# Masked cross-attention, projection, layer norms and gated feed-forward over sixteen sequences

A Trainium2 kernel in Tile, and a series of changes to it. Each change is traced through the code, then its result is given.

The kernel works through four blocks of four sequences: `keys` and `queries` make K, V and Q, `scores`, `flip` and `values` do the softmax attention, and the generators in `Stream` put the next block's matmuls, or in the last block the first projection rounds, between them. `O_round` multiplies pairs of attention outputs by `wo` with seven half-size products, `settle` applies the second layer norm, and `FFN` runs each 4-by-2 block product with 26 products from `PRODUCTS`, whose operands are blocks and sums kept in `Left` and `Right`. Large SBUF tiles share 44 slots of the tag `unit`, 512-wide results share 14 slots of `tmp`, and matmul outputs use the eight PSUM banks. The matmul engine is scheduled by hand in program order; on the other engines the framework orders work by data dependence and gives a tile its slot at its first write.

## The inputs

The reference program's inputs, by name, type and shape:

~~~text
x: float32 [16, 128, 1024]
ctx_4096: float32 [16, 128, 1024]
mask_SxS2_bk0: bool [128, 128]
L0_xattn_w_q: float32 [1024, 1024]
L0_xattn_w_k: float32 [256, 1024]
L0_xattn_w_v: float32 [256, 1024]
L0_xattn_w_out: float32 [1024, 1024]
L0_ffn_w12: float32 [2048, 1024]
L0_ffn_b12: float32 [2048]
L0_ffn_w3: float32 [1024, 1024]
L0_ffn_b3: float32 [1024]
~~~

## The kernel

This version passes the check below.

~~~python
from collections import deque
from contextlib import ExitStack
import concourse.bass as bass
import concourse.tile as tile
from concourse import mybir
from concourse.bass import ds, ts
from concourse.masks import make_identity
from concourse._compat import with_exitstack
F32 = mybir.dt.float32
U8 = mybir.dt.uint8
AF = mybir.ActivationFunctionType
ALU = mybir.AluOpType
AX = mybir.AxisListType
PSUM = bass.MemoryType.PSUM
P = 128
D = 1024
KC = D // P
HC = KC // 2
B = 16
S = 128
G = 8
GH = 2
GL = 4
HPG = 4
DH = 32
KV = G * DH
BLK = 4
NBLK = B // BLK
TOK = BLK * S
QSCALE = 1.0 / DH**0.5
FMIN = -3.4028234663852886e38
EPS = 1e-5
M = 1024
NUNIT = 44
NTMP = 14
LEFT = [
    (6, "-", 7), (8, "+", 10), (13, "+", 15), (4, "+", 5), (0, "+", 19), (2, "+", 6), (21, "-", 7),
    (9, "+", 11), (23, "+", 22), (1, "+", 20), (2, "+", 10), (8, "+", 26), (7, "+", 18), (19, "-", 27),
    (12, "+", 13), (0, "+", 4), (28, "-", 31), (3, "+", 23), (14, "+", 21), (30, "+", 34), (8, "+", 30),
    (1, "+", 33), (3, "-", 36), (11, "+", 38), (7, "+", 15), (8, "+", 12), (14, "-", 18), (26, "+", 42),
]
LEFT_DUE = [0, 1, 3, 4, 4, 5, 5, 6, 6, 7, 9, 9, 10, 13, 14, 16, 16, 17, 18, 18, 19, 20, 21, 21, 22, 24, 25, 25]
RIGHT = [
    (5, "+", 7), (0, "-", 1), (9, "-", 2), (7, "-", 6), (5, "+", 11), (4, "-", 12), (9, "-", 4), (2, "-", 0),
    (8, "-", 15), (11, "-", 3), (2, "+", 17), (5, "+", 14), (0, "-", 4), (3, "-", 7), (21, "-", 20),
    (6, "-", 15), (3, "+", 10), (1, "-", 21),
]
PRODUCTS = [
    (16, 5, 3, 22), (17, 4, 1, 24), (0, 1, 4, 21), (18, 8, 7, 18), (20, 10, 4, 13), (22, 12, 6, 19),
    (24, 11, 3, 11), (25, 2, 12, 0), (21, 13, 6, 10), (27, 14, 2, 23), (28, 16, 10, 14), (9, 18, 1, 4),
    (26, 19, 9, 16), (29, 9, 2, 9), (30, 20, 8, 17), (3, 6, 5, 20), (32, 15, 0, 25), (33, 17, 5, 15),
    (35, 4, 11, None), (36, 22, 8, 12), (37, 3, 5, 1), (39, 21, 8, 8), (40, 23, 11, 6), (5, 24, 0, 3),
    (41, 25, 7, None), (43, 5, 7, 7),
]
NEGATIVE = {23, 13, 11, 9, 8}
TERMS = {
    16: [(23, 1)], 14: [(18, -1)], 11: [(19, 1)], 10: [(14, 1)], 9: [(13, -1), (24, -1)], 8: [(15, -1)],
    7: [(12, 1), (16, -1)], 6: [(10, -1), (17, 1)], 5: [(8, 1), (11, -1), (16, 1)], 4: [(8, 1)],
    3: [(13, 1), (14, 1), (22, 1)], 2: [(9, -1), (10, 1), (25, 1)], 1: [(11, 1), (21, 1)], 0: [(9, 1), (20, 1)],
}
NBLOCK, NPROD, LEAD = 8, 26, 10
class Stream:
    def __init__(self):
        self.work, self.debt = deque(), 0.0
    def add(self, *gens):
        self.work.extend(gens)
    def run(self, cost):
        self.debt += cost
        while self.work and self.debt > 0:
            try:
                self.debt -= next(self.work[0])
            except StopIteration:
                self.work.popleft()
        if not self.work:
            self.debt = 0.0
    def finish(self):
        while self.work:
            self.run(1e9)
@with_exitstack
def xattn_ffn_kernel(
    ctx: ExitStack,
    tc: tile.TileContext,
    x: bass.AP,
    xT: bass.AP,
    ctxT: bass.AP,
    mask: bass.AP,
    wkv: bass.AP,
    wq: bass.AP,
    wo: bass.AP,
    w12: bass.AP,
    b12: bass.AP,
    w3: bass.AP,
    b3: bass.AP,
    out: bass.AP,
):
    nc = tc.nc
    ctx.enter_context(tc.manual_schedule(engines={mybir.EngineType.PE}))
    const = ctx.enter_context(tc.tile_pool(name="const", bufs=1))
    units = ctx.enter_context(tc.tile_pool(name="units", bufs=NUNIT))
    temps = ctx.enter_context(tc.tile_pool(name="temps", bufs=NTMP))
    small = ctx.enter_context(tc.tile_pool(name="small", bufs=8))
    psum = ctx.enter_context(tc.tile_pool(name="psum", bufs=8, space=PSUM))
    def unit(shape, name):
        return units.tile([P, *shape], F32, tag="unit", name=name)
    def temp(shape, name):
        return temps.tile([P, *shape], F32, tag="tmp", name=name)
    def bank(name):
        return psum.tile([P, 512], F32, tag="ps", name=name)
    ident = const.tile([P, P], F32, tag="ident", name="ident")
    make_identity(nc, ident)
    fmin = const.tile([P, 1], F32, tag="fmin", name="fmin")
    nc.gpsimd.memset(fmin, FMIN)
    eps = const.tile([P, 1], F32, tag="eps", name="eps")
    nc.gpsimd.memset(eps, EPS)
    drop = const.tile([P, S], U8, tag="drop", name="drop")
    b12_sb = const.tile([P, 2 * KC], F32, tag="b12", name="b12_sb")
    def load(src, shape, name):
        t = unit(shape, name)
        nc.sync.dma_start(t, src)
        return t
    def chain(ps, pairs, cost=0.87, start=True, stop=True):
        for i, (lhsT, rhs) in enumerate(pairs):
            nc.tensor.matmul(
                ps, lhsT, rhs, start=start and i == 0, stop=stop and i == len(pairs) - 1,
                skip_group_check=True,
            )
            yield cost
    def mean_var(xt, dst, name):
        st = small.tile([P, 2, nc.vector.BN_STATS_DIM], F32, tag="st", name=f"st_{name}")
        for h in range(2):
            nc.vector.bn_stats(st[:, h, :], xt[:, ts(h, 512)])
        mv = small.tile([P, 2], F32, tag="mv", name=f"mv_{name}")
        nc.vector.bn_aggr(mv, st)
        nc.vector.tensor_copy(dst, mv)
    def inv_std(mr):
        nc.scalar.activation(mr[:, 1, :], mr[:, 1, :], AF.Sqrt, bias=eps)
        nc.vector.reciprocal(mr[:, 1, :], mr[:, 1, :])
    def weight_sums(Bs, name, eng):
        (B11, B12), (B21, B22) = Bs
        T1, T2, T4 = ([unit([2, 512], f"{name}_T{i}_{h}") for h in range(2)] for i in (1, 2, 4))
        for t, a, b in ((T1, B12, B11), (T2, B22, T1), (B12, B22, B12), (T4, B21, T2)):
            for h in range(2):
                eng.tensor_sub(t[h], a[h], b[h])
        return {1: B11, 2: B21, 3: B22, 4: T4, 5: T1, 6: T2, 7: B12}
    def left_sums(As, name, eng):
        (A11, A12), (A21, A22) = As
        Sm = [unit([2, HC, P], f"{name}_S{i}") for i in range(2)]
        S1, S2, S3, S4 = Sm[0][:, 0], Sm[0][:, 1], Sm[1][:, 0], Sm[1][:, 1]
        eng.tensor_add(S1, A21, A22)
        eng.tensor_sub(S2, S1, A11)
        eng.tensor_sub(S3, A11, A21)
        eng.tensor_sub(S4, A12, S2)
        return {1: A11, 2: A12, 3: S4, 4: A22, 5: S1, 6: S2, 7: S3}
    def product(A, R, i):
        return [(A[i][:, c, :], R[i][c // 2][:, c % 2, :]) for c in range(HC)]
    def seven(A, R, name, done):
        b1 = bank(f"{name}_b1")
        yield from chain(b1, product(A, R, 1), stop=False)
        p1 = temp([512], f"{name}_p1")
        nc.scalar.copy(p1, b1)
        b6 = bank(f"{name}_b6")
        yield from chain(b6, product(A, R, 6))
        u1 = temp([512], f"{name}_u1")
        nc.vector.tensor_add(u1, b6, p1)
        b5 = bank(f"{name}_b5")
        yield from chain(b5, product(A, R, 5), stop=False)
        u3 = temp([512], f"{name}_u3")
        nc.vector.tensor_add(u3, b5, u1)
        yield from chain(b1, product(A, R, 2), start=False)
        done((0, 0), None, b1)
        b7 = bank(f"{name}_b7")
        yield from chain(b7, product(A, R, 7), stop=False)
        done((1, 1), u3, b7)
        yield from chain(b5, product(A, R, 3), start=False)
        done((0, 1), u1, b5)
        yield from chain(b7, product(A, R, 4), start=False)
        done((1, 0), u1, b7)
    def put(eng, out, a, op, b):
        (eng.tensor_add if op == "+" else eng.tensor_sub)(out, a, b)
    class Right:
        def __init__(self, block, name):
            self.v, self.block, self.name = {}, block, name
            self.order = []
            for r in (r for _, r, _, _ in PRODUCTS):
                self.need(r)
        def need(self, r):
            if r in self.order:
                return
            if r >= NBLOCK:
                a, _, b = RIGHT[r - NBLOCK]
                self.need(a)
                self.need(b)
            self.order.append(r)
        def advance(self, count):
            for r in self.order[len(self.v) : max(count, 0)]:
                if r < NBLOCK:
                    self.v[r] = self.block(*divmod(r, 2))
                    continue
                a, op, b = RIGHT[r - NBLOCK]
                self.v[r] = unit([2, 512], f"{self.name}_R{r}")
                put(nc.vector, self.v[r], self.v[a], op, self.v[b])
    class Left:
        def __init__(self, blocks, name):
            self.v, self.name = list(blocks), name
        def advance(self, due):
            while (i := len(self.v) - 16) < len(LEFT) and LEFT_DUE[i] <= due:
                if i % 4 == 0:
                    self.group = unit([4, 2, P], f"{self.name}_L{i // 4}")
                a, op, b = LEFT[i]
                t = self.group[:, i % 4]
                put(nc.gpsimd, t, self.v[a], op, self.v[b])
                self.v.append(t)
    def bilinear(A, R, name, hook, finish=None, direct=None):
        sign = {n: -1 if n in NEGATIVE else 1 for _, _, _, n in PRODUCTS if n is not None}
        left = {n: len(TERMS.get(n, ())) + (n in sign) for n in {*sign, *TERMS}}
        banks, have = {}, {}
        def term(n, t, s, psum=False, own=False):
            left[n] -= 1
            if direct is not None and n < NBLOCK:
                direct(n, t, s, psum, left[n] == 0)
                return
            if n not in have:
                have[n] = (t, s, own)
                return
            (a, sa, keep), b, sb = have.pop(n), t, s
            out = a if keep else temp([512], f"{name}_n{n}")
            if sa == sb:
                nc.vector.tensor_add(out, b, a)
            elif sa > 0:
                nc.vector.tensor_sub(out, a, b)
            else:
                nc.vector.tensor_sub(out, b, a)
            have[n] = (out, sa if sa == sb else 1, True)
            if left[n] == 0:
                value(n, *have.pop(n)[:2])
        def value(n, t, s):
            if n < NBLOCK:
                finish(n, t)
            for m, terms in TERMS.items():
                for k, e in terms:
                    if k == n:
                        term(m, t, s * e)
        def evict(n, ps):
            if n in TERMS and (n in have or (direct is not None and n < NBLOCK)):
                term(n, ps, sign[n], psum=True)
                return
            t = temp([512], f"{name}_c{n}")
            nc.scalar.copy(t, ps)
            if n in TERMS:
                term(n, t, sign[n], own=True)
            else:
                value(n, t, sign[n])
        for i, (l, r, k, n) in enumerate(PRODUCTS):
            start = k not in banks
            if start:
                banks[k] = bank(f"{name}_b{k}")
            stop = not any(k == p[2] for p in PRODUCTS[i + 1 :])
            yield from chain(banks[k], [(A.v[l][:, c, :], R.v[r][:, c, :]) for c in range(2)], start=start, stop=stop)
            if n is not None and (n in TERMS or any(n == m for t in TERMS.values() for m, _ in t)):
                evict(n, banks[k])
            hook(i)
    blocks = [{} for _ in range(NBLK)]
    def load_ctx(b):
        blocks[b]["ctx"] = [load(ctxT[b, q // 2][:, ts(q % 2, 2), :], [2, TOK], f"ctx_{b}_{q}") for q in range(4)]
    def load_x(b):
        blk = blocks[b]
        blk["xs"] = [load(x[BLK * b + t], [D], f"xs_{b}_{t}") for t in range(BLK)]
        blk["xT"] = [load(xT[b, q // 2][:, ts(q % 2, 2), :], [2, TOK], f"xT_{b}_{q}") for q in range(4)]
        blk["mr"] = small.tile([P, 2, BLK], F32, tag="mra", name=f"mr_a{b}")
    def stats(b, t):
        blk = blocks[b]
        mean_var(blk["xs"][t], blk["mr"][:, :, t], f"a{b}_{t}")
    def spread(b):
        blk = blocks[b]
        mr = blk["mr"]
        inv_std(mr)
        there = tc.dram_tile([2, BLK, P], F32, name=f"mr_dram_{b}")
        nc.sync.dma_start(there.rearrange("k t p -> p k t"), mr)
        blk["mrb"] = []
        for k in range(2):
            t = temp([TOK], f"mrb_{b}_{k}")
            nc.sync.dma_start(t, there[k].rearrange("t p -> (t p)").partition_broadcast(P))
            blk["mrb"].append(t)
    def make_pick():
        n = 2 * BLK
        pick = unit([n, P], "pick")[:n]
        nc.vector.tensor_copy(pick, ident[:n, :n].unsqueeze(2).to_broadcast([n, n, P]))
        return pick
    def spread_by_PE(b, pick):
        blk = blocks[b]
        mr = blk["mr"]
        inv_std(mr)
        n = 2 * BLK
        pt = bank(f"mrt_{b}")
        nc.tensor.transpose(pt[:n, :P], mr.rearrange("p k t -> p (k t)"), ident)
        rows = temp([P], f"rows_{b}")[:n]
        nc.vector.tensor_copy(rows, pt[:n, :P])
        blk["mrb"] = []
        for k in range(2):
            ps = bank(f"mrp_{b}_{k}")
            for t in range(BLK):
                nc.tensor.matmul(ps[:, ts(t, P)], pick[:, k * BLK + t, :], rows, start=True, stop=True)
            tt = temp([TOK], f"mrb_{b}_{k}")
            nc.scalar.copy(tt, ps)
            blk["mrb"].append(tt)
    def norm(b, k):
        blk = blocks[b]
        t = blk["xT"][k // 2][:, k % 2, :]
        nc.vector.tensor_sub(t, t, blk["mrb"][0])
        nc.vector.tensor_mul(t, t, blk["mrb"][1])
    def key_value(b):
        blk = blocks[b]
        blk["KT"], blk["V"] = unit([GH, TOK], f"K_{b}"), unit([BLK, KV], f"V_{b}")
    def key_pair(b, c, k):
        return wkv_sb[k // 2][:, k % 2, ts(c, P)], blocks[b]["ctx"][k // 2][:, k % 2, :]
    def value_pair(b, t, k):
        return blocks[b]["ctx"][k // 2][:, k % 2, ts(t, S)], wkv_sb[k // 2][:, k % 2, KV:]
    def put_keys(b, c, ps):
        nc.scalar.activation(blocks[b]["KT"][:, c, :], ps, AF.Copy, scale=QSCALE)
    def put_values(b, t, ps):
        nc.vector.tensor_copy(blocks[b]["V"][:, t, :], ps[:, :KV])
    def keys(b):
        key_value(b)
        for c in range(GH):
            ps = bank(f"pk_{b}_{c}")
            yield from chain(ps, [key_pair(b, c, k) for k in range(KC)])
            put_keys(b, c, ps)
            norm(b, c)
        for t in range(BLK):
            ps = bank(f"pv_{b}_{t}")
            yield from chain(ps[:, :KV], [value_pair(b, t, k) for k in range(KC)], cost=0.48)
            put_values(b, t, ps)
            norm(b, 2 + t)
        norm(b, 6)
        norm(b, 7)
    def first_keys():
        key_value(0)
        pk = [bank(f"pk_0_{c}") for c in range(GH)]
        pv = [bank(f"pv_0_{t}") for t in range(BLK)]
        for k in range(KC):
            ends = {"start": k == 0, "stop": k == KC - 1}
            for c in range(GH):
                nc.tensor.matmul(pk[c], *key_pair(0, c, k), **ends)
            for t in range(BLK):
                nc.tensor.matmul(pv[t][:, :KV], *value_pair(0, t, k), **ends)
        for c in range(GH):
            put_keys(0, c, pk[c])
        for t in range(BLK):
            put_values(0, t, pv[t])
    def query_pair(b, c, k):
        return wq_sb[c // HC][k // 2][:, k % 2, ts(c % HC, P)], blocks[b]["xT"][k // 2][:, k % 2, :]
    def put_queries(b, c, ps):
        nc.scalar.copy(blocks[b]["QT"][c // 2][:, c % 2, :], ps)
    def queries(b):
        blk = blocks[b]
        blk["QT"] = []
        for c in range(KC):
            if c % 2 == 0:
                blk["QT"].append(unit([2, TOK], f"QT_{b}_{c // 2}"))
            if b + 1 < NBLK:
                if c == 1:
                    load_x(b + 1)
                if 2 <= c < 6:
                    stats(b + 1, c - 2)
                if c == 6:
                    spread(b + 1)
            if b == 0 and c < HPG:
                if c == 0:
                    pq = [bank(f"pq_0_{i}") for i in range(HPG)]
                    for k in range(KC):
                        norm(0, k)
                        for i in range(HPG):
                            nc.tensor.matmul(pq[i], *query_pair(0, i, k), start=k == 0, stop=k == KC - 1)
                            yield 0.87
                put_queries(b, c, pq[c])
                continue
            ps = bank(f"pq_{b}_{c}")
            yield from chain(ps, [query_pair(b, c, k) for k in range(KC)])
            put_queries(b, c, ps)
    OT, spilled = {}, {}
    def scores(b, bt, gh):
        blk = blocks[b]
        toks = ts(bt % BLK, S)
        ps = [bank(f"s_{bt}_{gh}_{gl}").rearrange("p (h k) -> p h k", h=HPG) for gl in range(GL)]
        for j in range(HPG):
            for gl in range(GL):
                rows = ds(gl * DH, DH)
                nc.tensor.matmul(
                    ps[gl][:, j, :], blk["QT"][gh * 2 + j // 2][rows, j % 2, toks], blk["KT"][rows, gh, toks],
                    start=True, stop=True,
                )
        numbers = []
        for gl in range(GL):
            nc.vector.copy_predicated(
                ps[gl],
                drop.unsqueeze(1).to_broadcast([P, HPG, S]),
                fmin.unsqueeze(1).to_broadcast([P, HPG, S]),
            )
            nmax = small.tile([P, HPG], F32, tag="nmax", name=f"nmax_{bt}_{gh}_{gl}")
            nc.vector.tensor_reduce(nmax, ps[gl], AX.X, ALU.max, negate=True)
            p = temp([HPG, S], f"p_{bt}_{gh}_{gl}")
            total = small.tile([P, HPG], F32, tag="sum", name=f"sum_{bt}_{gh}_{gl}")
            for j in range(HPG):
                nc.scalar.activation(
                    p[:, j, :], ps[gl][:, j, :], AF.Exp, bias=nmax[:, j : j + 1],
                    accum_out=total[:, j : j + 1],
                )
            inv = small.tile([P, HPG], F32, tag="inv", name=f"inv_{bt}_{gh}_{gl}")
            nc.vector.reciprocal(inv, total)
            nc.gpsimd.tensor_mul(p, p, inv.unsqueeze(2).to_broadcast([P, HPG, S]))
            numbers.append(p)
        return numbers
    def flip(bt, gh, gl, p):
        pt = bank(f"pt_{bt}_{gh}_{gl}").rearrange("p (h k) -> p h k", h=HPG)
        for j in range(HPG):
            nc.tensor.transpose(pt[:, j, :], p[:, j, :], ident)
        pT = temp([HPG, S], f"pT_{bt}_{gh}_{gl}")
        nc.vector.tensor_copy(pT, pt)
        return pT
    def values(b, bt, gh, pTs):
        if gh == 0:
            OT[bt] = unit([KC, S], f"OT_{bt}")
        o = bank(f"o_{bt}_{gh}").rearrange("p (h k) -> p h k", h=HPG)
        for gl in range(GL):
            nc.tensor.matmul(
                o[ds(gl * DH, DH), :, :], blocks[b]["V"][:, bt % BLK, ts(gh * GL + gl, DH)], pTs[gl],
                start=True, stop=True,
            )
        nc.scalar.copy(OT[bt][:, ts(gh, HPG), :], o)
        if gh == GH - 1 and b + 1 < NBLK:
            spilled[bt] = tc.dram_tile([P, KC, S], F32, name=f"OT_dram_{bt}")
            nc.sync.dma_start(spilled[bt], OT.pop(bt))
    x1_dram, xn_dram, xnT = {}, {}, {}
    def load_wo():
        wo_sb.extend(
            [[load(wo[2 * h + i, j], [2, 512], f"wo_{h}_{j}_{i}") for i in range(2)] for j in range(2)] for h in range(2)
        )
        yield 0.0
    def load_pair(r):
        for t in (2 * r, 2 * r + 1):
            if t in spilled:
                OT[t] = load(spilled[t], [KC, S], f"OTr_{t}")
        pair_in[r] = [load(x[t], [D], f"xp_{t}") for t in (2 * r, 2 * r + 1)]
    pair_in, left_in = {}, {}
    def left_O(r):
        A = [OT.pop(t) for t in (2 * r, 2 * r + 1)]
        left_in[r] = left_sums([[A[t][:, ts(h, HC), :] for h in range(2)] for t in range(2)], f"O{r}", nc.gpsimd)
    def into(xp):
        def done(rc, s, ps):
            part = xp[rc[0]][:, ts(rc[1], 512)]
            if s is not None:
                nc.gpsimd.tensor_add(part, part, s)
            nc.vector.tensor_add(part, part, ps)
        return done
    def O_round(r):
        R = wo_R[0]
        xp = pair_in.pop(r)
        if r + 1 < B // 2:
            load_pair(r + 1)
        yield from seven(left_in.pop(r), R, f"O{r}", into(xp))
        if r + 1 < B // 2:
            left_O(r + 1)
        after[r] = xp
    after = {}
    def settle(r):
        xp = after.pop(r)
        mr = small.tile([P, 2, 2], F32, tag="mrf", name=f"mr_f{r}")
        for i in range(2):
            mean_var(xp[i], mr[:, :, i], f"f{r}_{i}")
        inv_std(mr)
        for i in range(2):
            t = 2 * r + i
            xn = unit([D], f"xn_{t}")
            nc.vector.tensor_scalar(
                xn, xp[i], mr[:, 0, i : i + 1], mr[:, 1, i : i + 1], ALU.subtract, ALU.mult,
            )
            nc.gpsimd.tensor_add(xp[i], xp[i], b3_sb)
            x1_dram[t] = tc.dram_tile([P, D], F32, name=f"x1_dram_{t}")
            nc.sync.dma_start(x1_dram[t], xp[i])
            if t < B // 2:
                xn_in[t] = xn
            else:
                xn_dram[t] = tc.dram_tile([P, D], F32, name=f"xn_dram_{t}")
                nc.sync.dma_start(xn_dram[t], xn)
    xn_in = {}
    def turn(t):
        T, i = divmod(t, B // 2)
        half, j = divmod(i, BLK)
        if T == 0:
            if j == 0:
                for q in range(4):
                    xnT[q, half] = unit([2, 512], f"xnT_{q}_{half}")
            xn = xn_in.pop(t)
        else:
            if j == 0:
                xnT_dram[half] = tc.dram_tile([KC, P, 512], F32, name=f"xnT_dram_{half}")
            xn = load(xn_dram[t], [D], f"xnr_{t}")
            turned = unit([KC, P], f"xt_{t}")
        for h in range(2):
            pt = bank(f"xt_{t}_{h}").rearrange("p (c k) -> p c k", c=HC)
            for c in range(HC):
                nc.tensor.transpose(pt[:, c, :], xn[:, ts(h * HC + c, P)], ident)
                yield 0.17
            if T == 1:
                nc.scalar.copy(turned[:, ts(h, HC), :], pt)
                continue
            for i in range(2):
                dst, src = xnT[2 * h + i, half][:, :, ts(j, P)], pt[:, ts(i, 2), :]
                if i == 0:
                    nc.vector.tensor_copy(dst, src)
                else:
                    nc.scalar.copy(dst, src)
        if T == 1:
            nc.sync.dma_start(xnT_dram[half].rearrange("k p t -> p k t")[:, :, ts(j, P)], turned)
    xnT_dram = {}
    wkv_sb = [unit([2, 512], f"wkv_{q}") for q in range(4)]
    blocks[0]["ctx"] = [unit([2, TOK], f"ctx_0_{q}") for q in range(4)]
    for q in range(4):
        for k in range(2):
            nc.sync.dma_start(wkv_sb[q][:, k, :], wkv[q, 0][:, k, :])
            nc.scalar.dma_start(blocks[0]["ctx"][q][:, k, :], ctxT[0, q // 2][:, 2 * (q % 2) + k, :])
    load_x(0)
    wq_sb = [[load(wq[q, i], [2, 512], f"wq_{i}_{q}") for q in range(4)] for i in range(2)]
    nc.sync.dma_start(b12_sb, b12)
    nc.sync.dma_start(drop, mask)
    nc.vector.tensor_scalar(drop, drop, 0.0, None, ALU.is_equal)
    wo_sb, wo_R = [], []
    def sums_wo():
        wo_R.append(weight_sums(wo_sb, "wo", nc.vector))
        load_pair(0)
        left_O(0)
        yield 0.0
    stream = Stream()
    pick = make_pick()
    first_keys()
    for t in range(BLK):
        stats(0, t)
    spread_by_PE(0, pick)
    load_ctx(1)
    stream.add(queries(0))
    stream.finish()
    pending = None
    EARLY = 4
    for b in range(NBLK):
        if b + 1 < NBLK:
            stream.add(keys(b + 1))
            if b + 2 == NBLK:
                stream.add(load_wo())
            stream.add(queries(b + 1))
            share = 86.0 / 8
        else:
            stream.add(sums_wo())
            stream.add(*(O_round(r) for r in range(EARLY)))
            share = (24.4 * EARLY - 20.0) / 8
        for i in range(BLK * GH):
            bt, gh = b * BLK + i // GH, i % GH
            if b + 2 < NBLK and i == 4:
                load_ctx(b + 2)
            p = scores(b, bt, gh)
            stream.run(share * 0.4)
            pTs = []
            for gl in range(GL):
                if pending is not None:
                    pb, pbt, pgh, pp = pending
                    pTs.append(flip(pbt, pgh, gl, pp[gl]))
                stream.run(share * 0.15)
            if pending is not None:
                values(pb, pbt, pgh, pTs)
            pending = (b, bt, gh, p)
        if b + 1 < NBLK:
            stream.finish()
    pb, pbt, pgh, pp = pending
    stream.run(9.0)
    pTs = []
    for gl in range(GL):
        pTs.append(flip(pbt, pgh, gl, pp[gl]))
        stream.run(2.5)
    stream.finish()
    values(pb, pbt, pgh, pTs)
    hT_dram = {}
    raw, A, x1_in = {}, {}, {}
    NF = 8
    NR = NF + 4
    def load_left(k):
        if k < NF:
            raw[k] = [load(w12[k % 4, q], [4, 2, P], f"w12_{k}_{q}") for q in range(4)]
            v = [raw[k][q][:, i] for i in range(4) for q in range(4)]
        else:
            src = hT_dram[k - NF]
            raw[k] = [load(src[ds(2 * q, 2)].rearrange("c p t -> p c t"), [2, 512], f"h_{k}_{q}") for q in range(4)]
            v = [raw[k][q][:, :, ts(i, P)] for i in range(4) for q in range(4)]
        A[k] = Left(v, f"A{k}")
    def load_x1(k):
        x1_in[k] = [load(x1_dram[4 * (k - NF) + i], [D], f"x1_{k}_{i}") for i in range(4)]
    def gated(k):
        T, j = divmod(k, 4)
        gate, held = {}, {}
        def finish(n, t):
            i, c = divmod(n, 2)
            m = 2 * j + i // 2
            if i % 2 == 0:
                bg = b12_sb[:, m : m + 1]
                sg = temp([512], f"sg_{k}_{n}")
                nc.scalar.activation(sg, t, AF.Sigmoid, bias=bg)
                nc.vector.scalar_tensor_tensor(sg, t, bg, sg, ALU.add, ALU.mult)
                gate[m, c] = sg
            else:
                held[m, c] = t
            if (m, c) in gate and (m, c) in held:
                g = gate[m, c]
                nc.vector.scalar_tensor_tensor(g, held[m, c], b12_sb[:, KC + m : KC + m + 1], g, ALU.add, ALU.mult)
                nc.sync.dma_start(hT_dram[2 * T + c][m], g)
        return {"finish": finish}
    def summed(k):
        def direct(n, t, s, in_psum, last):
            i, c = divmod(n, 2)
            part = x1_in[k][i][:, ts(c, 512)]
            put(nc.vector if in_psum else nc.gpsimd, part, part, "+" if s > 0 else "-", t)
            if last:
                nc.sync.dma_start(out[4 * (k - NF) + i][:, ts(c, 512)], part)
        return {"direct": direct}
    def FFN(k, R):
        if k < NF and k % 4 == 0:
            for c in range(2):
                hT_dram[2 * (k // 4) + c] = tc.dram_tile([KC, P, 512], F32, name=f"hT_dram_{k // 4}_{c}")
        def hook(i):
            A[k].advance(i + LEAD)
            if k % 4 == 3 and k < NF:
                rights[k // 4 + 1].advance(i - 1)
            else:
                R.advance(i + NPROD - 1)
            if k + 1 >= NF and k + 1 < NR and i == 22:
                load_x1(k + 1)
            if k + 1 < NR:
                if i == 15:
                    load_left(k + 1)
                if i > 15:
                    A[k + 1].advance(i + LEAD - NPROD)
        yield from bilinear(A[k], R, f"F{k}", hook, **(gated(k) if k < NF else summed(k)))
    rights = [
        Right(lambda q, c: xnT[q, c], "xnT0"),
        Right(lambda q, c: load(xnT_dram[c][ds(2 * q, 2)].rearrange("k p t -> p k t"), [2, 512], f"xnTr_{q}_{c}"), "xnT1"),
        Right(lambda q, c: load(w3[q, c], [2, 512], f"w3_{q}_{c}"), "w3"),
    ]
    b3_sb = unit([D], "b3_sb")
    nc.sync.dma_start(b3_sb, b3.partition_broadcast(P))
    for r in range(EARLY):
        settle(r)
    for r in range(EARLY, B // 2):
        stream.add(O_round(r))
        if r < 7:
            for i in ((0,), (1, 2), (3,))[r - EARLY]:
                stream.run(8.0)
                stream.work.appendleft(turn(2 * i + 1))
                stream.work.appendleft(turn(2 * i))
        else:
            load_left(0)
            for i in range(7):
                rights[0].advance(12 + 2 * i)
                stream.run(3.44)
            A[0].advance(LEAD - 2)
        stream.finish()
        settle(r)
    for k in range(NR):
        stream.add(FFN(k, rights[k // 4]))
        if k in (1, 2):
            for t in range(4 * k + 4, 4 * k + 8):
                stream.run(8.0)
                stream.work.appendleft(turn(t))
        stream.finish()
def _blocks(wT):
    import numpy as np
    k, n = wT.shape
    return np.ascontiguousarray(wT.reshape(4, 2, P, n // 512, 512).transpose(0, 3, 2, 1, 4))
def kernel(**inputs):
    import numpy as np
    import concourse.bacc as bacc
    from concourse.bass_utils import run_bass_kernel_spmd
    a = {k: np.asarray(v) for k, v in inputs.items()}
    wq, wo = a["L0_xattn_w_q"], a["L0_xattn_w_out"]
    wq = wq.reshape(GH, GL, HPG, DH, D).transpose(0, 2, 1, 3, 4).reshape(D, D)
    wo = wo.reshape(D, GH, GL, HPG, DH).transpose(0, 1, 3, 2, 4).reshape(D, D)
    wkv = np.concatenate([a["L0_xattn_w_k"], a["L0_xattn_w_v"]], axis=0)
    w12 = a["L0_ffn_w12"].reshape(2, 4, 2, P, 4, 2, P).transpose(1, 4, 6, 2, 0, 5, 3)
    xT, ctxT = (
        a[n].reshape(NBLK, TOK, 2, HC, P).transpose(0, 2, 4, 3, 1) for n in ("x", "ctx_4096")
    )
    ins = {
        "x": a["x"],
        "xT": xT,
        "ctxT": ctxT,
        "mask": a["mask_SxS2_bk0"],
        "wkv": _blocks(wkv.T),
        "wq": _blocks(wq.T),
        "wo": _blocks(wo.T),
        "w12": w12.reshape(4, 4, P, 4, 2, P),
        "b12": a["L0_ffn_b12"].reshape(2 * KC, P).T,
        "w3": _blocks(a["L0_ffn_w3"].T),
        "b3": a["L0_ffn_b3"],
    }
    nc = bacc.Bacc("TRN2", target_bir_lowering=False, num_devices=1)
    arrays, args = {}, []
    for name, v in ins.items():
        v = np.ascontiguousarray(v)
        arrays[f"in_{name}_dram"] = v
        args.append(
            nc.dram_tensor(f"in_{name}_dram", v.shape, mybir.dt.from_np(v.dtype), kind="ExternalInput").ap()
        )
    args.append(nc.dram_tensor("out_0_dram", (B, S, D), F32, kind="ExternalOutput").ap())
    with tile.TileContext(nc) as tc:
        xattn_ffn_kernel(tc, *args)
    r = run_bass_kernel_spmd(nc, [arrays], core_ids=[0])
    return r.results[0]["out_0_dram"]
~~~

## The check

Each version is built for the chip and then run in the instruction-level simulator with its race detector on. The run must end, and the outputs must be finite and agree with the reference within bounds. A version can fail by a data race (a PSUM bank conflict among them), a semaphore race, a deadlock, NaN or inf, wrong values, a read of memory that it has not written, or a refusal by the build. The simulator fills memory that was never written with NaN and refuses most reads of bytes that still belong to an earlier tile. Tile gives a tile its slot at its first write; tiles of one tag take their slots in the order in which the code first writes them, while other ready work may be reordered; a deadlock over slots is found when the kernel is built.

## Change 1, to the kernel above

~~~diff
--- before.py
+++ after.py
@@ -364,6 +364,13 @@
                     stats(b + 1, c - 2)
                 if c == 6:
                     spread(b + 1)
+            if b + 1 == NBLK:
+                if c == 3:
+                    wo_R.append(weight_sums(wo_sb, "wo", nc.vector))
+                if c == 5:
+                    load_pair(0)
+                if c == 6:
+                    left_O(0)
             if b == 0 and c < HPG:
                 if c == 0:
                     pq = [bank(f"pq_0_{i}") for i in range(HPG)]
~~~

The change makes `queries` for the last block call `weight_sums` on `wo_sb`, then `load_pair(0)` and `left_O(0)`, with `sums_wo` left in place. Two things are to be checked: whether the `B12` tiles inside `wo_R[0]` hold `B22 - B12` when `O_round` reads them, and whether the `unit` tiles added in `queries` get slots without blocking tiles first written later.

`weight_sums` contains the step `(B12, B22, B12)`, which overwrites the two `B12` tiles of `wo_sb` in place, and it returns those tiles as entry 7. The stream of `b == 2` is `keys(3)`, `load_wo()`, `queries(3)`, so at `c == 3` the weights are loaded and `wo_R[0][7]` becomes B22 - B12.

At `b == 3`, `sums_wo` stands ahead of every `O_round` and calls `weight_sums` on the same `wo_sb`. The step now writes B22 - (B22 - B12) = B12 into the same tiles. `O_round` takes `R = wo_R[0]`, so product 7 multiplies S3 by B12. Its bank `b7` feeds `done((1, 1), u3, b7)` and `done((1, 0), u1, b7)`, both halves of the odd sequence of every pair.

The calls in `queries` add 6, 4 and 2 `unit` tiles. At `c == 6` there are K and V (4), Q (8), `xT` (4), the second half of `wq` (4), `wo` (8), these 12 and two `OT` tiles: 42 of 44. Slots suffice; the projection is wrong.

Verdict: it gives wrong values.

Result: the version gave wrong values.

~~~text
output 0 (16, 128, 1024): relative error 5.086e-01 (under 2e-2 is asked for); farthest at (3, 22, 191): -0.8239825963973999 for 6.38051700592041
~~~

## Change 2, to the kernel above

~~~diff
--- before.py
+++ after.py
@@ -656,9 +656,9 @@
         else:
             load_left(0)
             for i in range(7):
-                rights[0].advance(12 + 2 * i)
+                rights[0].advance(10 + i)
                 stream.run(3.44)
-            A[0].advance(LEAD - 2)
+            A[0].advance(6)
         stream.finish()
         settle(r)
     for k in range(NR):
~~~

The change makes fewer of the `rights[0]` sums and of the `A[0]` sums before the last `O_round` finishes, leaving the rest to the hooks of `FFN(0)`. Two things are to be checked: whether every `R.v[r]` and `A.v[l]` is written before the product of `FFN(0)` that reads it, and whether the `unit` tiles, in their new first-write order around `settle(7)`, all get slots.

`Right.order` has 26 entries and begins 5, 4, 1, 7, 8, 0, 9, 2, 10, 6, 11, 12, 13, 14, 15, 16. The loop ends with 16 of them. Product 0 reads entry 5, the first. `hook(0)` runs before product 1 and makes 25 entries; `hook(1)` makes the last, 25, which only product 24 reads. `A[0].advance(6)` makes left sums 16 to 24, and product 0 reads 16. `hook(i)` goes on to due `i + 10`, while product `i + 1` needs sums due by `i + 1`. Every operand precedes its reader.

The last round holds 14 `wo` tiles, 8 `xnT`, `b3_sb`, 2 input tiles and 4 left operand tiles: 29. `load_left(0)` adds 4, nine right sums 9, three groups 3: 45. The 45th waits for B11, last read by product 1 of `O_round(7)`, whose inputs are all written earlier.

After the round 27 remain. `settle(7)` adds 2 and `FFN(0)` nine sums and four groups: 42. With those five of `settle(7)` gone, `load_left(1)` and three groups reach 44.

Verdict: it passes the check.

Result: the version passed the check.

## Change 3, to the kernel above

~~~diff
--- before.py
+++ after.py
@@ -31,8 +31,8 @@
 FMIN = -3.4028234663852886e38
 EPS = 1e-5
 M = 1024
-NUNIT = 44
-NTMP = 14
+NUNIT = 43
+NTMP = 16
 LEFT = [
     (6, "-", 7), (8, "+", 10), (13, "+", 15), (4, "+", 5), (0, "+", 19), (2, "+", 6), (21, "-", 7),
     (9, "+", 11), (23, "+", 22), (1, "+", 20), (2, "+", 10), (8, "+", 26), (7, "+", 18), (19, "-", 27),
@@ -177,28 +177,13 @@
         done((1, 0), u1, b7)
     def put(eng, out, a, op, b):
         (eng.tensor_add if op == "+" else eng.tensor_sub)(out, a, b)
-    class Right:
-        def __init__(self, block, name):
-            self.v, self.block, self.name = {}, block, name
-            self.order = []
-            for r in (r for _, r, _, _ in PRODUCTS):
-                self.need(r)
-        def need(self, r):
-            if r in self.order:
-                return
-            if r >= NBLOCK:
-                a, _, b = RIGHT[r - NBLOCK]
-                self.need(a)
-                self.need(b)
-            self.order.append(r)
-        def advance(self, count):
-            for r in self.order[len(self.v) : max(count, 0)]:
-                if r < NBLOCK:
-                    self.v[r] = self.block(*divmod(r, 2))
-                    continue
-                a, op, b = RIGHT[r - NBLOCK]
-                self.v[r] = unit([2, 512], f"{self.name}_R{r}")
-                put(nc.vector, self.v[r], self.v[a], op, self.v[b])
+    def right_sums(Bs, name):
+        R = list(Bs)
+        for a, op, b in RIGHT:
+            t = unit([2, 512], f"{name}_R{len(R)}")
+            put(nc.vector, t, R[a], op, R[b])
+            R.append(t)
+        return R
     class Left:
         def __init__(self, blocks, name):
             self.v, self.name = list(blocks), name
@@ -255,7 +240,7 @@
             if start:
                 banks[k] = bank(f"{name}_b{k}")
             stop = not any(k == p[2] for p in PRODUCTS[i + 1 :])
-            yield from chain(banks[k], [(A.v[l][:, c, :], R.v[r][:, c, :]) for c in range(2)], start=start, stop=stop)
+            yield from chain(banks[k], [(A.v[l][:, c, :], R[r][:, c, :]) for c in range(2)], start=start, stop=stop)
             if n is not None and (n in TERMS or any(n == m for t in TERMS.values() for m, _ in t)):
                 evict(n, banks[k])
             hook(i)
@@ -612,9 +597,10 @@
                 nc.sync.dma_start(hT_dram[2 * T + c][m], g)
         return {"finish": finish}
     def summed(k):
+        xp = x1_in.pop(k)
         def direct(n, t, s, in_psum, last):
             i, c = divmod(n, 2)
-            part = x1_in[k][i][:, ts(c, 512)]
+            part = xp[i][:, ts(c, 512)]
             put(nc.vector if in_psum else nc.gpsimd, part, part, "+" if s > 0 else "-", t)
             if last:
                 nc.sync.dma_start(out[4 * (k - NF) + i][:, ts(c, 512)], part)
@@ -625,23 +611,14 @@
                 hT_dram[2 * (k // 4) + c] = tc.dram_tile([KC, P, 512], F32, name=f"hT_dram_{k // 4}_{c}")
         def hook(i):
             A[k].advance(i + LEAD)
-            if k % 4 == 3 and k < NF:
-                rights[k // 4 + 1].advance(i - 1)
-            else:
-                R.advance(i + NPROD - 1)
-            if k + 1 >= NF and k + 1 < NR and i == 22:
-                load_x1(k + 1)
             if k + 1 < NR:
-                if i == 15:
+                if i == 8:
                     load_left(k + 1)
-                if i > 15:
+                if i == 14 and k + 1 >= NF:
+                    load_x1(k + 1)
+                if i > 8:
                     A[k + 1].advance(i + LEAD - NPROD)
         yield from bilinear(A[k], R, f"F{k}", hook, **(gated(k) if k < NF else summed(k)))
-    rights = [
-        Right(lambda q, c: xnT[q, c], "xnT0"),
-        Right(lambda q, c: load(xnT_dram[c][ds(2 * q, 2)].rearrange("k p t -> p k t"), [2, 512], f"xnTr_{q}_{c}"), "xnT1"),
-        Right(lambda q, c: load(w3[q, c], [2, 512], f"w3_{q}_{c}"), "w3"),
-    ]
     b3_sb = unit([D], "b3_sb")
     nc.sync.dma_start(b3_sb, b3.partition_broadcast(P))
     for r in range(EARLY):
@@ -655,14 +632,23 @@
                 stream.work.appendleft(turn(2 * i))
         else:
             load_left(0)
-            for i in range(7):
-                rights[0].advance(12 + 2 * i)
-                stream.run(3.44)
+            R = right_sums([xnT[q, c] for q in range(4) for c in range(2)], "xnT0")
             A[0].advance(LEAD - 2)
         stream.finish()
         settle(r)
     for k in range(NR):
-        stream.add(FFN(k, rights[k // 4]))
+        now = R
+        if k == 3:
+            now, R = R, right_sums(
+                [
+                    load(xnT_dram[c][ds(2 * q, 2)].rearrange("k p t -> p k t"), [2, 512], f"xnTr_{q}_{c}")
+                    for q in range(4) for c in range(2)
+                ],
+                "xnT1",
+            )
+        if k == 7:
+            now, R = R, right_sums([load(w3[q, j], [2, 512], f"w3_{q}_{j}") for q in range(4) for j in range(2)], "w3")
+        stream.add(FFN(k, now))
         if k in (1, 2):
             for t in range(4 * k + 4, 4 * k + 8):
                 stream.run(8.0)
~~~

The change replaces the incremental `Right` class with `right_sums`, which issues a whole set at once, moves `load_left` and `load_x1` earlier, and sets `NUNIT` to 43 and `NTMP` to 16. Two things are to be checked: whether the resized `units` and `temps` pools fit in SBUF, and whether `right_sums` at `k == 3` and `k == 7` gets `unit` slots without needing later-written `A[k]` groups.

A `unit` tile takes 4 KiB per partition and a `tmp` tile 2 KiB. 43 × 4 + 16 × 2 is 204 KiB, equal to 44 × 4 + 14 × 2; the SBUF page of the Trainium skill gives about 208 KiB usable. The pools fit.

At `k == 3`, `right_sums` writes 8 loads and 18 sums before `stream.add(FFN(k, now))`. The hooks of `FFN(2)` ended at `A[3].advance(9)`: 12 left sums in three groups. They serve products 0 to 9. Product 10 reads left 28, in the fourth group, which `hook(0)` of `FFN(3)` writes after all 26 tiles.

After product 9 the old set keeps 16 tiles: blocks 3 to 6 and sums 9 and 15 to 25. The four `w12` tiles and three groups, which feed later left sums, make 23. The other 20 slots go to the eight loads and sums 8 to 19. Sum 20 finds none. The old tiles wait for product 10 or later, product 10 waits for the fourth group, and that group's slot comes behind sum 20: a circle.

Verdict: it deadlocks.

Result: the version deadlocked.

~~~text
DeadlockException: Deadlock detected!
Tile xnT1_R20_5953 (needed by I-5954, InstTensorTensor from kernel.py::179) is waiting for a slot of tag 'unit' of pool 'units' (bufs=43); all of that tag's slots are held by A3_L0_5850, A3_L1_5874, A3_L2_5896, w12_3_0_5747, w12_3_1_5749, w12_3_2_5751, w12_3_3_5753, xnT0_R15_5094, xnT0_R16_5096, xnT0_R17_5098, xnT0_R18_5100, xnT0_R19_5102, xnT0_R20_5104, xnT0_R21_5106, xnT0_R22_5108, xnT0_R23_5110, xnT0_R24_5112, xnT0_R25_5114, xnT0_R9_5082, xnT1_R10_5933, xnT1_R11_5935, xnT1_R12_5937, xnT1_R13_5939, xnT1_R14_5941, xnT1_R15_5943, xnT1_R16_5945, xnT1_R17_5947, xnT1_R18_5949, xnT1_R19_5951, xnT1 [cut]
If the tiles on a line above must be live at the same time, raise bufs= for their tag or give some of them another tag.
  line 696, in kernel: with tile.TileContext(nc) as tc:
~~~

## Change 4, to the kernel above

~~~diff
--- before.py
+++ after.py
@@ -628,7 +628,7 @@
             if k % 4 == 3 and k < NF:
                 rights[k // 4 + 1].advance(i - 1)
             else:
-                R.advance(i + NPROD - 1)
+                R.advance(i + 14 if k == 0 else NPROD)
             if k + 1 >= NF and k + 1 < NR and i == 22:
                 load_x1(k + 1)
             if k + 1 < NR:
~~~

The change advances the current `Right` to `i + 14` entries in the hook of `FFN(0)`, and to `NPROD` in the other hooks that advance it. Two things are to be checked: whether every `R.v[r]` is written before the product that reads it, and whether the last `rights[0]` sums, now first written among the `A[0]` groups, get `unit` slots without a circular wait.

The argument parses as `i + 14` for `k == 0` and as `NPROD`, 26, otherwise. Before `FFN(0)` the loop ends with `rights[0].advance(24)`. A smaller count gives an empty slice, so hooks 0 to 10 add nothing; `hook(11)` writes sum 24 and `hook(12)` sum 25. Products 23 and 24 read them, and products 0 to 22 need at most 24 entries. At `k == 4` and `k == 8` the preceding hooks left 24 entries, and `hook(0)` writes both remaining sums. Every operand is written ahead of its product.

At the start of `FFN(0)` the `unit` tiles are 8 `xnT`, 16 sums, 4 `w12`, 3 groups, 2 `xp`, 2 `xn` and `b3_sb`: 36. The hooks add groups at 0, 6, 9 and 12 and the two sums at 11 and 12, which makes 42 of 44 with nothing released.

Sum 24 reads 3 and 10, sum 25 reads 1 and 21, all made earlier. Both stand ahead of `load_left(1)` at `i == 15`. By then the five tiles of `settle(7)` need only their own stores and adds; 37 + 4 + 3 is 44.

Verdict: it passes the check.

Result: the version passed the check.

## Change 5, on top of change 2

~~~diff
--- before.py
+++ after.py
@@ -364,6 +364,13 @@
                     stats(b + 1, c - 2)
                 if c == 6:
                     spread(b + 1)
+            if b + 1 == NBLK:
+                if c == 3:
+                    wo_R.append(weight_sums(wo_sb, "wo", nc.vector))
+                if c == 5:
+                    load_pair(0)
+                if c == 6:
+                    left_O(0)
             if b == 0 and c < HPG:
                 if c == 0:
                     pq = [bank(f"pq_0_{i}") for i in range(HPG)]
@@ -378,6 +385,7 @@
             yield from chain(ps, [query_pair(b, c, k) for k in range(KC)])
             put_queries(b, c, ps)
     OT, spilled = {}, {}
+    wo_sb, wo_R = [], []
     def scores(b, bt, gh):
         blk = blocks[b]
         toks = ts(bt % BLK, S)
@@ -483,6 +491,8 @@
                 xn_dram[t] = tc.dram_tile([P, D], F32, name=f"xn_dram_{t}")
                 nc.sync.dma_start(xn_dram[t], xn)
     xn_in = {}
+    def load_xn(t):
+        xn_in[t] = load(xn_dram[t], [D], f"xnr_{t}")
     def turn(t):
         T, i = divmod(t, B // 2)
         half, j = divmod(i, BLK)
@@ -494,7 +504,7 @@
         else:
             if j == 0:
                 xnT_dram[half] = tc.dram_tile([KC, P, 512], F32, name=f"xnT_dram_{half}")
-            xn = load(xn_dram[t], [D], f"xnr_{t}")
+            xn = xn_in.pop(t)
             turned = unit([KC, P], f"xt_{t}")
         for h in range(2):
             pt = bank(f"xt_{t}_{h}").rearrange("p (c k) -> p c k", c=HC)
@@ -524,12 +534,6 @@
     nc.sync.dma_start(b12_sb, b12)
     nc.sync.dma_start(drop, mask)
     nc.vector.tensor_scalar(drop, drop, 0.0, None, ALU.is_equal)
-    wo_sb, wo_R = [], []
-    def sums_wo():
-        wo_R.append(weight_sums(wo_sb, "wo", nc.vector))
-        load_pair(0)
-        left_O(0)
-        yield 0.0
     stream = Stream()
     pick = make_pick()
     first_keys()
@@ -549,7 +553,6 @@
             stream.add(queries(b + 1))
             share = 86.0 / 8
         else:
-            stream.add(sums_wo())
             stream.add(*(O_round(r) for r in range(EARLY)))
             share = (24.4 * EARLY - 20.0) / 8
         for i in range(BLK * GH):
@@ -628,7 +631,7 @@
             if k % 4 == 3 and k < NF:
                 rights[k // 4 + 1].advance(i - 1)
             else:
-                R.advance(i + NPROD - 1)
+                R.advance(i + 14 if k == 0 else NPROD)
             if k + 1 >= NF and k + 1 < NR and i == 22:
                 load_x1(k + 1)
             if k + 1 < NR:
@@ -665,6 +668,7 @@
         stream.add(FFN(k, rights[k // 4]))
         if k in (1, 2):
             for t in range(4 * k + 4, 4 * k + 8):
+                load_xn(t)
                 stream.run(8.0)
                 stream.work.appendleft(turn(t))
         stream.finish()
~~~

The change moves the work of `sums_wo` into `queries` for the last block, delays `rights[0]` sums in `FFN(0)`, and loads `xn` through `load_xn` ahead of `turn`. Two things are to be checked: whether every `R.v[r]` is written before its product in `FFN(0)`, and whether `unit` tiles claimed early in `queries` and `load_xn` get slots without waiting on work behind them.

`rights[0].advance(10 + i)` leaves 16 entries, and `hook(i)` of `FFN(0)` goes on to `i + 14`. Before product p there are max(16, p + 13). Product 5 needs 12 entries and has 18, product 10 needs 16 and has 23, product 11 needs 19 and has 24, product 12 needs 20 and has 25; from product 13 on all 26 exist. Each operand precedes its product.

`load_wo()` stands before `queries(3)` in the stream, and `weight_sums` now runs once. At `c == 6` the `unit` tiles are K and V (4), Q (8), `xT` (4), the second half of `wq` (4), `wo` (8), the 12 new ones and two `OT`: 42 of 44.

Each `load_xn(t)` precedes its turn by one `stream.run(8.0)`. Up to `hook(15)` of `FFN(1)`: 26 right tiles, 4 `w12`, 7 groups, 4 `xnr`, 3 `xt`, which is 44 without a release. `load_left(2)` comes after turns 8 to 10, whose `xnr` and `xt` need nothing later. Those six slots cover its four tiles, the `xt` of turn 11 and the first group of `A[2]`; turn 11 then frees two for the other two groups. `FFN(2)` has the same counts.

Verdict: it passes the check.

Result: the version passed the check.

## Change 6, on top of change 4

~~~diff
--- before.py
+++ after.py
@@ -177,28 +177,13 @@
         done((1, 0), u1, b7)
     def put(eng, out, a, op, b):
         (eng.tensor_add if op == "+" else eng.tensor_sub)(out, a, b)
-    class Right:
-        def __init__(self, block, name):
-            self.v, self.block, self.name = {}, block, name
-            self.order = []
-            for r in (r for _, r, _, _ in PRODUCTS):
-                self.need(r)
-        def need(self, r):
-            if r in self.order:
-                return
-            if r >= NBLOCK:
-                a, _, b = RIGHT[r - NBLOCK]
-                self.need(a)
-                self.need(b)
-            self.order.append(r)
-        def advance(self, count):
-            for r in self.order[len(self.v) : max(count, 0)]:
-                if r < NBLOCK:
-                    self.v[r] = self.block(*divmod(r, 2))
-                    continue
-                a, op, b = RIGHT[r - NBLOCK]
-                self.v[r] = unit([2, 512], f"{self.name}_R{r}")
-                put(nc.vector, self.v[r], self.v[a], op, self.v[b])
+    def right_sums(Bs, name):
+        R = list(Bs)
+        for a, op, b in RIGHT:
+            t = unit([2, 512], f"{name}_R{len(R)}")
+            put(nc.vector, t, R[a], op, R[b])
+            R.append(t)
+        return R
     class Left:
         def __init__(self, blocks, name):
             self.v, self.name = list(blocks), name
@@ -255,7 +240,7 @@
             if start:
                 banks[k] = bank(f"{name}_b{k}")
             stop = not any(k == p[2] for p in PRODUCTS[i + 1 :])
-            yield from chain(banks[k], [(A.v[l][:, c, :], R.v[r][:, c, :]) for c in range(2)], start=start, stop=stop)
+            yield from chain(banks[k], [(A.v[l][:, c, :], R[r][:, c, :]) for c in range(2)], start=start, stop=stop)
             if n is not None and (n in TERMS or any(n == m for t in TERMS.values() for m, _ in t)):
                 evict(n, banks[k])
             hook(i)
@@ -612,9 +597,10 @@
                 nc.sync.dma_start(hT_dram[2 * T + c][m], g)
         return {"finish": finish}
     def summed(k):
+        xp = x1_in.pop(k)
         def direct(n, t, s, in_psum, last):
             i, c = divmod(n, 2)
-            part = x1_in[k][i][:, ts(c, 512)]
+            part = xp[i][:, ts(c, 512)]
             put(nc.vector if in_psum else nc.gpsimd, part, part, "+" if s > 0 else "-", t)
             if last:
                 nc.sync.dma_start(out[4 * (k - NF) + i][:, ts(c, 512)], part)
@@ -625,23 +611,14 @@
                 hT_dram[2 * (k // 4) + c] = tc.dram_tile([KC, P, 512], F32, name=f"hT_dram_{k // 4}_{c}")
         def hook(i):
             A[k].advance(i + LEAD)
-            if k % 4 == 3 and k < NF:
-                rights[k // 4 + 1].advance(i - 1)
-            else:
-                R.advance(i + 14 if k == 0 else NPROD)
-            if k + 1 >= NF and k + 1 < NR and i == 22:
-                load_x1(k + 1)
             if k + 1 < NR:
-                if i == 15:
+                if i == 8:
                     load_left(k + 1)
-                if i > 15:
+                if i == 14 and k + 1 >= NF:
+                    load_x1(k + 1)
+                if i > 8:
                     A[k + 1].advance(i + LEAD - NPROD)
         yield from bilinear(A[k], R, f"F{k}", hook, **(gated(k) if k < NF else summed(k)))
-    rights = [
-        Right(lambda q, c: xnT[q, c], "xnT0"),
-        Right(lambda q, c: load(xnT_dram[c][ds(2 * q, 2)].rearrange("k p t -> p k t"), [2, 512], f"xnTr_{q}_{c}"), "xnT1"),
-        Right(lambda q, c: load(w3[q, c], [2, 512], f"w3_{q}_{c}"), "w3"),
-    ]
     b3_sb = unit([D], "b3_sb")
     nc.sync.dma_start(b3_sb, b3.partition_broadcast(P))
     for r in range(EARLY):
@@ -655,14 +632,23 @@
                 stream.work.appendleft(turn(2 * i))
         else:
             load_left(0)
-            for i in range(7):
-                rights[0].advance(12 + 2 * i)
-                stream.run(3.44)
+            R = right_sums([xnT[q, c] for q in range(4) for c in range(2)], "xnT0")
             A[0].advance(LEAD - 2)
         stream.finish()
         settle(r)
     for k in range(NR):
-        stream.add(FFN(k, rights[k // 4]))
+        now = R
+        if k == 3:
+            now, R = R, right_sums(
+                [
+                    load(xnT_dram[c][ds(2 * q, 2)].rearrange("k p t -> p k t"), [2, 512], f"xnTr_{q}_{c}")
+                    for q in range(4) for c in range(2)
+                ],
+                "xnT1",
+            )
+        if k == 7:
+            now, R = R, right_sums([load(w3[q, j], [2, 512], f"w3_{q}_{j}") for q in range(4) for j in range(2)], "w3")
+        stream.add(FFN(k, now))
         if k in (1, 2):
             for t in range(4 * k + 4, 4 * k + 8):
                 stream.run(8.0)
~~~

The change replaces the incremental `Right` class with `right_sums`, which issues all sums of a set at once, and moves `load_left` and `load_x1` to earlier products. Two things are to be checked: whether the sets made at `k == 3` and `k == 7` get `unit` slots without waiting on `A[k]` groups first written after them, and whether `x1_in[k]` is filled before `summed(k)` pops it.

At `k == 3` the call of `right_sums` writes eight loads and 18 sums, all ahead of `stream.add(FFN(k, now))`. The hooks of `FFN(2)` reached `A[3].advance(9)`, 12 left sums in three groups, enough for products 0 to 9. Product 10 reads left 28 in the fourth group, written by `hook(0)` of `FFN(3)`.

Products 0 to 9 free ten tiles of the old set, counting blocks 0 and 7 that no product reads; 16 stay. With four `w12` tiles and three groups that is 23 of 44. The 21 others take the loads and sums 8 to 20. Sum 20 was the last reader of block 0, so sum 21 gets its slot; sum 21 frees block 7 for sum 22. Sum 23 finds none. The 16 old tiles wait for product 10 or later, product 10 for the fourth group, and that group stands behind sum 23 in first-write order.

`load_x1(k + 1)` at `i == 14` of `FFN(7)` to `FFN(10)` precedes `x1_in.pop(k)`, since `stream.finish()` ends each `FFN` first. That place holds; the slots form a circle.

Verdict: it deadlocks.

Result: the version deadlocked.

~~~text
DeadlockException: Deadlock detected!
Tile xnT1_R23_5959 (needed by I-5960, InstTensorTensor from kernel.py::179) is waiting for a slot of tag 'unit' of pool 'units' (bufs=44); all of that tag's slots are held by A3_L0_5850, A3_L1_5874, A3_L2_5896, w12_3_0_5747, w12_3_1_5749, w12_3_2_5751, w12_3_3_5753, xnT0_R15_5094, xnT0_R16_5096, xnT0_R17_5098, xnT0_R18_5100, xnT0_R19_5102, xnT0_R20_5104, xnT0_R21_5106, xnT0_R22_5108, xnT0_R23_5110, xnT0_R24_5112, xnT0_R25_5114, xnT0_R9_5082, xnT1_R10_5933, xnT1_R11_5935, xnT1_R12_5937, xnT1_R13_5939, xnT1_R14_5941, xnT1_R15_5943, xnT1_R16_5945, xnT1_R17_5947, xnT1_R18_5949, xnT1_R19_5951, xnT1 [cut]
If the tiles on a line above must be live at the same time, raise bufs= for their tag or give some of them another tag.
  line 696, in kernel: with tile.TileContext(nc) as tc:
~~~
